# A change to a kernel

A Trainium2 kernel in raw Bass. Each change is traced through the code before it is run; then its result is given, and at the end why.

## The inputs

From the reference program:

~~~python
kernel_name = 'mk_gnn_ffn_d2_gnn_r32_0a91ad'
~~~

The reference program's inputs, by name, type and shape:

~~~text
x: float32 [3125, 256]
src: int32 [50000]
dst: int32 [50000]
edge_type_16: int32 [50000]
L0_gnn_W_self: float32 [3, 256, 256]
L0_gnn_W_neigh: float32 [3, 256, 256]
L0_gnn_bias: float32 [3, 256]
L0_ffn_gamma: float32 [256]
L0_ffn_beta: float32 [256]
L0_ffn_Wr: float32 [256, 8]
L0_ffn_br: float32 [8]
L0_ffn_W1: float32 [8, 256, 512]
L0_ffn_b1: float32 [8, 512]
L0_ffn_W2: float32 [8, 512, 256]
L0_ffn_b2: float32 [8, 256]
L1_gnn_relvectors: float32 [16, 256]
L1_gnn_w_ih: float32 [768, 256]
L1_gnn_w_hh: float32 [768, 256]
L1_gnn_b_ih: float32 [768]
L1_gnn_b_hh: float32 [768]
L1_ffn_gate_w: float32 [256, 16]
L1_ffn_gate_b: float32 [16]
L1_ffn_w1: float32 [16, 256, 512]
L1_ffn_b1: float32 [16, 512]
L1_ffn_w2: float32 [16, 512, 256]
L1_ffn_b2: float32 [16, 256]
L1_ffn_gamma: float32 [256]
L1_ffn_beta: float32 [256]
~~~

## The kernel

This version passes the check below. Parts that the changes do not touch are left out, as marked.

~~~python
from contextlib import ExitStack, contextmanager
import numpy as np
import concourse.bass as bass
from concourse import mybir
F32 = mybir.dt.float32
F16 = mybir.dt.float16
I32 = mybir.dt.int32
ALU = mybir.AluOpType
ACT = mybir.ActivationFunctionType
AX = mybir.AxisListType
P = 128
N_NODES = 3125
D = 256
KD = D // P
N_EDGES = 50000
N_REL = 16
NT = -(-N_NODES // P)
NP = NT * P
LAST = N_NODES - (NT - 1) * P
ET = -(-N_EDGES // P)
# ... lines 21 to 28 stand in the diff
LAYERS = 3
# ... lines 30 to 37 stand in the diff
    pass
class Plan:
    pass
def max_tiles(experts):
    return 2 * NP // P + experts
@contextmanager
def semaphores(nc, tag):
    held = []
    def sem(name):
        held.append(nc.alloc_semaphore(tag + name))
        return held[-1]
    yield sem
    nc.clear_and_free_semaphores(held)
    nc.all_engine_barrier()
def at_start(k):
    return isinstance(k, int) and k == 0
def tile_loop(engine, step):
    step(0, 0)
    step(0, 1)
    with engine.Fori(1, NT // 2) as k:
        step(k, 0)
        step(k, 1)
    step(NT // 2, 0)
def rows(t):
    return bass.ds(t * P, P)
def uses(b):
    return NT // 2 + (1 - b)
# ... lines 65 to 98 stand in the diff
        with nc.Block() as block:
            @block.sync
            def _(sp):
                sp.wait_ge(padded, 1)
                for a, n in enumerate(names):
                    sp.dma_start(raw[:, a, 0:FG, :], ins[n][0:FG * P * P].rearrange(
                        "(g p e) -> p g e", g=FG, p=P)).then_inc(loaded, 16)
                    sp.dma_start(raw[0:REST, a, FG, :], ins[n][FG * P * P:FULL_ET * P].rearrange(
                        "(p e) -> p e", e=P)).then_inc(loaded, 16)
                    sp.dma_start(raw[REST:REST + 1, a, FG, 0:EDGE_TAIL], ins[n][FULL_ET * P:N_EDGES].rearrange(
# ... lines 109 to 152 stand in the diff
                nc.vector.scalar_tensor_tensor(inside[:], ps_low[:], last_node[:, 0:1], key[:], ALU.is_le, ALU.mult)
                dve.drain()
                nc.vector.scalar_tensor_tensor(key[:], inside[:], -1000.0, number[:], ALU.mult, ALU.add)
                dve.drain()
                nc.vector.tensor_reduce(left[:], key[:], AX.X, ALU.min)
                dve.drain()
                nc.vector.tensor_scalar(col[:, 0:1], left[:], 1000.0, float(ET - 1), ALU.add, ALU.min)
                nc.vector.scalar_tensor_tensor(key[:], number[:], 1.0, inside[:], ALU.add, ALU.mult)
                dve.drain()
                nc.vector.tensor_reduce(after[:], key[:], AX.X, ALU.max)
                dve.drain()
                nc.vector.scalar_tensor_tensor(left[:], col[:, 0:1], -1.0, after[:], ALU.mult, ALU.add)
                dve.drain()
                nc.vector.tensor_scalar(left_i[:], left[:], -1.0, None, ALU.add)
                dve.drain()
                nc.vector.tensor_scalar(left_i[:], left_i[:], 1, None, ALU.arith_shift_right)
                dve.drain()
                nc.vector.tensor_scalar(col[:, 1:2], left_i[:], 1.0, 1.0, ALU.max, ALU.add).then_inc(counted, 1)
# ... lines 171 to 209 stand in the diff
                sp.wait_ge(zeroed, 1)
                sp.dma_start(dr.x0[0:N_NODES, :], ins["x"]).then_inc(filled, 16)
                sp.dma_start(dr.x0[N_NODES:NP, :], zeros[0:NP - N_NODES, :]).then_inc(filled, 16)
                with sp.Fori(0, dr.slots.shape[0] // P) as q:
                    sp.dma_start(dr.slots[rows(q), :], zeros[:]).then_inc(filled, 16)
                sp.wait_ge(filled, 16 * (2 + dr.slots.shape[0] // P))
# ... lines 216 to 239 stand in the diff
                nc.vector.reciprocal(degree[:], degree[:])
                dve.drain()
                nc.vector.tensor_tensor(cst.inv_deg[:], degree[:], some[:], ALU.mult)
# ... lines 243 to 280 stand in the diff
    nc.vector.bn_aggr(small[:, 6:8], small[:, 0:6])
    dve.drain()
    nc.vector.tensor_scalar(small[:, 8:9], small[:, 7:8], EPS, None, ALU.add).then_inc(var_ready, 1)
    dve.wait_ge(std_ready, count)
    nc.vector.reciprocal(small[:, 10:11], small[:, 9:10])
    dve.drain()
    return nc.vector.tensor_scalar(out, src, small[:, 6:7], small[:, 10:11], ALU.subtract, ALU.mult)
def project(nc, ins, cst, dr, layer, source, parts):
    norm = layer == 0
    with ExitStack() as ctx:
        tag = f"proj{layer}_"
        sb = lambda n, s, d=F32: ctx.enter_context(nc.sbuf_tensor(tag + n, s, d))
        sem = ctx.enter_context(semaphores(nc, tag))
# ... lines 294 to 301 left out
        ps_t = [ctx.enter_context(nc.psum_tensor(tag + f"ps_t{b}", [P, KD, P], F32)) for b in range(2)]
        ps_o = [ctx.enter_context(nc.psum_tensor(tag + f"ps_o{b}", [P, 2 * D], F32)) for b in range(2)]
# ... lines 304 to 307 left out
        turned, hT_ready, product = sem("turned"), sem("hT_ready"), sem("product")
        hi_ready, rest_ready, own_ready, lo_ready = sem("hi_ready"), sem("rest_ready"), sem("own_ready"), sem("lo_ready")
        with nc.Block() as block:
            @block.sync
            def _(sp):
# ... lines 313 to 316 left out
                def step(k, b):
                    t = k * 2 + b
                    if not at_start(k):
                        sp.wait_ge(normed if norm else turned, t - 1)
                    sp.dma_start(h[b][:], source[rows(t), :]).then_inc(h_loaded[b], 16)
                tile_loop(sp, step)
            @block.tensor
            def _(pe):
                pe.wait_ge(w_loaded, 16 * (2 * KD + 1))
                def step(k, b):
                    t = k * 2 + b
                    if norm:
                        pe.wait_ge(normed, t + 1)
                    else:
                        pe.wait_ge(h_loaded[b], (k + 1) * 16)
                    for c in range(KD):
                        last = nc.tensor.transpose(ps_t[b][:, c, :], hn[b][:, c * P:(c + 1) * P], cst.ident[:])
                    last.then_inc(turned, 1)
                    pe.wait_ge(hT_ready, t + 1)
                    if not at_start(k):
                        pe.wait_ge(own_ready, t - 1)
                    for c in range(KD):
                        last = nc.tensor.matmul(ps_o[b][:], hT[b][:, c, :], weights[:, c, :],
                                                start=c == 0, stop=c == KD - 1)
                    last.then_inc(product, 1)
                tile_loop(pe, step)
            @block.scalar
            def _(act):
                def step(k, b):
                    t = k * 2 + b
                    if norm:
                        act.wait_ge(var_ready, t + 1)
                        nc.scalar.activation(small[:, 9:10], small[:, 8:9], ACT.Sqrt).then_inc(std_ready, 1)
                    act.wait_ge(turned, t + 1)
                    nc.scalar.copy(hT[b][:], ps_t[b][:]).then_inc(hT_ready, 1)
                    act.wait_ge(product, t + 1)
                    nc.scalar.copy(parts[:, bass.ds(t, 1), 0:D].rearrange("p a d -> p (a d)"),
                                   ps_o[b][:, D:2 * D]).then_inc(hi_ready, 1)
                tile_loop(act, step)
            @block.vector
            def _(dve):
                def load_norm(k, b):
                    t = k * 2 + b
                    dve.wait_ge(h_loaded[b], (k + 1) * 16)
                    if not at_start(k):
                        dve.wait_ge(turned, t - 1)
                    normalize(nc, dve, hn[b][:], h[b][:], small, var_ready, std_ready, t + 1).then_inc(normed, 1)
                def step(k, b):
                    t = k * 2 + b
                    if norm:
                        load_norm(k, b)
                    dve.wait_ge(product, t + 1)
                    dve.wait_ge(hi_ready, t + 1)
                    if not at_start(k):
                        dve.wait_ge(lo_ready, t - 1)
                    nc.vector.tensor_tensor(rest[b][:], ps_o[b][:, D:2 * D],
                                            parts[:, bass.ds(t, 1), 0:D].rearrange("p a d -> p (a d)"),
                                            ALU.subtract).then_inc(rest_ready, 1)
                    if not at_start(k):
                        dve.wait_ge(stored[b], k * 16)
                    dve.wait_ge(w_loaded, 16 * (2 * KD + 1))
                    nc.vector.tensor_tensor(own[b][:], ps_o[b][:, 0:D], bias[:], ALU.add).then_inc(own_ready, 1)
# ... lines 379 to 381 left out
                def step(k, b):
                    t = k * 2 + b
                    pool.wait_ge(rest_ready, t + 1)
                    nc.gpsimd.tensor_tensor(parts[:, bass.ds(t, 1), D:2 * D].rearrange("p a d -> p (a d)"),
                                            rest[b][:], cst.lo_scale[:], ALU.mult).then_inc(lo_ready, 1)
                    pool.wait_ge(own_ready, t + 1)
                    pool.dma_start(dr.own[rows(t), :], own[b][:]).then_inc(stored[b], 16)
# ... lines 389 to 391 left out
def aggregate(nc, ins, cst, dr, tag, parts, target, relu=False, residual=None, relations=False):
    with ExitStack() as ctx:
        sb = lambda n, s, d=F32: ctx.enter_context(nc.sbuf_tensor(tag + n, s, d))
        sem = ctx.enter_context(semaphores(nc, tag))
        own = [sb(f"own{b}", [P, D]) for b in range(2)]
        before = [sb(f"before{b}", [P, D]) for b in range(2)] if residual is not None else None
        total = [sb(f"total{b}", [P, D]) for b in range(2)]
        out = [sb(f"out{b}", [P, D]) for b in range(2)]
        ps = [ctx.enter_context(nc.psum_tensor(tag + f"ps{b}", [P, 2 * D], F32)) for b in range(2)]
        loaded = [sem(f"loaded{b}") for b in range(2)]
        stored = [sem(f"stored{b}") for b in range(2)]
        summed, taken, ready, rel_ready = sem("summed"), sem("taken"), sem("ready"), sem("rel_ready")
        if relations:
# ... lines 405 to 407 left out
            ps_rel = [ctx.enter_context(nc.psum_tensor(tag + f"ps_rel{b}", [N_REL, BANK], F32)) for b in range(2)]
            v_loaded, rel_copied, rel_turned = sem("v_loaded"), sem("rel_copied"), sem("rel_turned")
        per_tile = 1 + (residual is not None)
        with nc.Block() as block:
            @block.sync
            def _(sp):
# ... lines 414 to 416 left out
                def step(k, b):
                    t = k * 2 + b
                    if not at_start(k):
                        sp.wait_ge(ready, t - 1)
                    sp.dma_start(own[b][:], dr.own[rows(t), :]).then_inc(loaded[b], 16)
                    if residual is not None:
                        sp.dma_start(before[b][:], residual[rows(t), :]).then_inc(loaded[b], 16)
                tile_loop(sp, step)
            @block.tensor
            def _(pe):
                if relations:
                    pe.wait_ge(v_loaded, 16)
                def step(k, b):
                    t = k * 2 + b
                    if relations:
                        pe.wait_ge(rel_copied, t + 1)
                        nc.tensor.transpose(ps_rel[b][:, 0:P], rel_in[b][:], cst.ident[:]).then_inc(rel_turned, 1)
                    if not at_start(k):
                        pe.wait_ge(taken, t - 1)
                    for s in range(NT):
                        last = nc.tensor.matmul(ps[b][:], cst.counts[:, bass.ds(t, 1), s, :].rearrange("p a n -> p (a n)"),
                                                parts[:, s, :], start=s == 0, stop=s == NT - 1 and not relations,
                                                skip_group_check=True)
                    if relations:
                        pe.wait_ge(rel_ready, t + 1)
                        last = nc.tensor.matmul(ps[b][:, 0:D], rel_T[b][:], vectors[:], start=False, stop=True,
                                                skip_group_check=True)
                    last.then_inc(summed, 1)
                tile_loop(pe, step)
            @block.scalar
            def _(act):
                def step(k, b):
                    t = k * 2 + b
                    if relations:
                        if not at_start(k):
                            act.wait_ge(rel_turned, t - 1)
                        nc.scalar.copy(rel_in[b][:], cst.rel_count[:, bass.ds(t, 1), 0:N_REL].rearrange(
                            "p a r -> p (a r)")).then_inc(rel_copied, 1)
                        act.wait_ge(rel_turned, t + 1)
                        if not at_start(k):
                            act.wait_ge(summed, t - 1)
                        nc.scalar.copy(rel_T[b][:], ps_rel[b][:, 0:P]).then_inc(rel_ready, 1)
# ... lines 459 to 461 left out
            def _(dve):
                def step(k, b):
                    t = k * 2 + b
                    dve.wait_ge(summed, t + 1)
                    if not at_start(k):
                        dve.wait_ge(stored[b], k * 16)
                    if relations:
                        nc.vector.tensor_copy(total[b][:], ps[b][:, 0:D])
                        dve.drain()
                        nc.vector.scalar_tensor_tensor(out[b][:], ps[b][:, D:2 * D], 1.0 / LO_SCALE, total[b][:],
                                                       ALU.mult, ALU.add).then_inc(taken, 1)
# ... lines 473 to 475 left out
                    nc.vector.scalar_tensor_tensor(total[b][:], ps[b][:, D:2 * D], 1.0 / LO_SCALE, total[b][:],
                                                   ALU.mult, ALU.add).then_inc(taken, 1)
                    dve.drain()
                    dve.wait_ge(loaded[b], (k + 1) * (16 * per_tile))
                    last = nc.vector.scalar_tensor_tensor(out[b][:], total[b][:], cst.inv_deg[:, bass.ds(t, 1)], own[b][:],
                                                          ALU.mult, ALU.add)
                    if relu:
                        dve.drain()
                        last = nc.vector.tensor_scalar(out[b][:], out[b][:], 0.0, None, ALU.max)
                    if residual is not None:
                        dve.drain()
                        last = nc.vector.tensor_tensor(out[b][:], out[b][:], before[b][:], ALU.add)
# ... lines 488 to 491 left out
                def step(k, b):
                    t = k * 2 + b
                    pool.wait_ge(taken if relations else ready, t + 1)
                    pool.dma_start(target[rows(t), :], out[b][:]).then_inc(stored[b], 16)
# ... lines 496 to 498 left out
def route(nc, cst, dr, tag, source, experts, router, router_bias, gamma, beta, tokens, plan):
    norms = 2 if gamma is not None else 1
    with ExitStack() as ctx:
        sb = lambda n, s, d=F32: ctx.enter_context(nc.sbuf_tensor(tag + n, s, d))
        sem = ctx.enter_context(semaphores(nc, tag))
        pb = lambda n, s: ctx.enter_context(nc.psum_tensor(tag + n, s, F32))
        E = experts
        weights = sb("router", [P, KD, E])
        bias = sb("bias", [P, E])
        scale, shift = (sb("gamma", [P, D]), sb("beta", [P, D])) if gamma is not None else (None, None)
# ... lines 509 to 518 left out
        key = sb("key", [P, NT, E])
# ... lines 520 to 523 left out
        upto = sb("upto", [P, E, NT])
        tiles = sb("tiles", [P, E])
        tiles_i = sb("tiles_i", [P, E], I32)
        ends = sb("ends", [P, E])
        ones = sb("ones_e", [P, E])
        base = sb("base", [P, E])
# ... lines 530 to 534 left out
        w_loaded, consts = sem("w_loaded"), sem("consts")
        loaded = [sem(f"loaded{b}") for b in range(2)]
        var_ready, std_ready, normed, kept = sem("var_ready"), sem("std_ready"), sem("normed"), sem("kept")
        turned, xT_ready, scored, logit_ready = sem("turned"), sem("xT_ready"), sem("scored"), sem("logit_ready")
# ... lines 539 to 542 left out
        with nc.Block() as block:
# ... lines 544 to 550 left out
                def step(k, b):
                    t = k * 2 + b
                    if not at_start(k):
                        sp.wait_ge(normed, t - 1)
                    sp.dma_start(x[b][:], source[rows(t), :]).then_inc(loaded[b], 16)
# ... lines 556 to 558 left out
                def step(k, b):
                    t = k * 2 + b
                    for n in range(norms):
                        act.wait_ge(var_ready, t * norms + n + 1)
                        nc.scalar.activation(small[:, 9:10], small[:, 8:9], ACT.Sqrt).then_inc(std_ready, 1)
                    act.wait_ge(turned, t + 1)
                    nc.scalar.copy(xT[b][:], ps_t[b][:]).then_inc(xT_ready, 1)
# ... lines 566 to 569 left out
            def _(pe):
                pe.wait_ge(w_loaded, 16 * n_w)
                def step(k, b):
                    t = k * 2 + b
                    pe.wait_ge(normed, t + 1)
                    for c in range(KD):
                        last = nc.tensor.transpose(ps_t[b][:, c, :], xn[b][:, c * P:(c + 1) * P], cst.ident[:])
                    last.then_inc(turned, 1)
                    pe.wait_ge(xT_ready, t + 1)
                    if not at_start(k):
                        pe.wait_ge(logit_ready, t - 1)
                    for c in range(KD):
                        last = nc.tensor.matmul(ps_l[b][:, 0:E], xT[b][:, c, :], weights[:, c, :],
                                                start=c == 0, stop=c == KD - 1)
                    last.then_inc(scored, 1)
# ... lines 585 to 678 left out
                def step(k, b):
                    t = k * 2 + b
                    pool.wait_ge(normed, t + 1)
                    nc.gpsimd.tensor_copy(tokens[:, bass.ds(t, 1), :].rearrange("p a d -> p (a d)"),
                                          xn[b][:]).then_inc(kept, 1)
# ... lines 684 to 691 left out
def run_experts(nc, cst, dr, tag, experts, w1, b1, w2, b2, function, plan):
    with ExitStack() as ctx:
        sb = lambda n, s, d=F32: ctx.enter_context(nc.sbuf_tensor(tag + n, s, d))
        sem = ctx.enter_context(semaphores(nc, tag))
        pb = lambda n, s: ctx.enter_context(nc.psum_tensor(tag + n, s, F32))
        E = experts
# ... lines 698 to 721 left out
        with nc.Block() as block:
# ... lines 723 to 753 left out
            def _(pe):
# ... lines 755 to 762 left out
                def step(e, k, b, start, end):
                    with pe.Fori(start, end) as q:
                        pe.wait_ge(w_loaded[b], k * 32 + 32)
                        pe.wait_ge(xT_ready, q + 1)
                        for c in range(KH):
                            for i in range(KD):
                                last = nc.tensor.matmul(ps_h[c][:, 0:P], up[b][:, i, c * P:(c + 1) * P], xT[:, i, :],
# ... lines 770 to 773 left out
                        for c in range(KH):
                            pe.wait_ge(hT_ready, q * KH + (c + 1))
                            last = nc.tensor.matmul(ps_y[:, 0:D], hT[:, c, :], down[b][:, c, :],
# ... lines 777 to 784 left out
                def step(e, k, b, start, end):
                    with act.Fori(start, end) as q:
                        for c in range(KH):
                            act.wait_ge(h_ready, q * KH + (c + 1))
                            nc.scalar.activation(hT[:, c, :], ps_h[c][:, 0:P], function,
                                                 bias=b1_col[:, bass.ds(e * KH + c, 1)]).then_inc(hT_ready, 1)
# ... lines 791 to 797 left out
                def step(e, k, b, start, end):
                    with dve.Fori(start, end) as q:
                        dve.wait_ge(x_turned, q + 2)
                        nc.vector.tensor_copy(xT[:], ps_x[:]).then_inc(xT_ready, 1)
                        dve.wait_ge(y_product, q + 1)
                        dve.wait_ge(y_free, q + 1)
                        nc.vector.tensor_tensor(y[:], ps_y[:, 0:D], b2_all[:, bass.ds(e, 1), :].rearrange(
                            "p a d -> p (a d)"), ALU.add).then_inc(y_ready, 1)
                expert_loop(dve, step)
def combine(nc, cst, dr, tag, plan, source, target, parts=None, normed_out=None, tokens=None, gamma=None, beta=None,
            output=None):
    final = output is not None
    with ExitStack() as ctx:
        sb = lambda n, s, d=F32: ctx.enter_context(nc.sbuf_tensor(tag + n, s, d))
        sem = ctx.enter_context(semaphores(nc, tag))
# ... lines 813 to 819 left out
        scale, shift = (sb("gamma", [P, D]), sb("beta", [P, D])) if final else (None, None)
        w_loaded = sem("w_loaded")
        loaded = [sem(f"loaded{b}") for b in range(2)]
# ... lines 823 to 827 left out
        with nc.Block() as block:
# ... lines 829 to 859 left out
            def _(pool):
                for t in range(NT):
# ... lines 862 to 864 left out
                    for c in range(2):
                        pool.indirect_dma_start(y[b][c][:], None, dr.slots,
                                                bass.IndirectOffsetOnAxis(ap=plan.slot[c][:, t:t + 1], axis=0)).then_inc(got[b], 16)
            @block.scalar
            def _(act):
                def step(k, b):
                    t = k * 2 + b
                    act.wait_ge(var_ready, t + 1)
                    nc.scalar.activation(small[:, 9:10], small[:, 8:9], ACT.Sqrt).then_inc(std_ready, 1)
                    if not final:
                        act.wait_ge(ready, t + 1)
                        nc.scalar.copy(parts[:, bass.ds(t, 1), 0:D].rearrange("p a d -> p (a d)"), hn[b][:]).then_inc(hi_ready, 1)
                        act.wait_ge(rest_ready, t + 1)
                        nc.scalar.activation(parts[:, bass.ds(t, 1), D:2 * D].rearrange("p a d -> p (a d)"), rest[b][:],
                                             ACT.Copy, scale=LO_SCALE).then_inc(lo_ready, 1)
                tile_loop(act, step)
            @block.vector
            def _(dve):
                if final:
                    dve.wait_ge(w_loaded, 32)
                def step(k, b):
# ... lines 886 to 889 left out
                    nc.vector.scalar_tensor_tensor(mixed[b][:], y[b][1][:], plan.weight[1][:, bass.ds(t, 1)], mixed[b][:],
                                                   ALU.mult, ALU.add).then_inc(taken, 1)
                    dve.drain()
                    dve.wait_ge(loaded[b], k * 16 + 16)
                    if not at_start(k):
                        dve.wait_ge(stored[b], k * (16 * stores))
                    if final:
# ... lines 897 to 905 left out
                        nc.vector.tensor_tensor(out[b][:], mixed[b][:], x[b][:], ALU.add).then_inc(ready, 1)
# ... lines 907 to 916 left out
def gru(nc, ins, cst, dr, sums, states, source, target):
    G = 3 * D
    with ExitStack() as ctx:
        sb = lambda n, s, d=F32: ctx.enter_context(nc.sbuf_tensor("gru_" + n, s, d))
        sem = ctx.enter_context(semaphores(nc, "gru_"))
# ... lines 922 to 927 left out
        before = [sb(f"before{b}", [P, D]) for b in range(2)]
# ... lines 929 to 939 left out
        loaded = [sem(f"loaded{b}") for b in range(2)]
        stored = [sem(f"stored{b}") for b in range(2)]
        turned, xT_ready, product = sem("turned"), sem("xT_ready"), sem("product")
# ... lines 943 to 945 left out
        with nc.Block() as block:
            @block.sync
            def _(sp):
# ... lines 949 to 952 left out
                def step(k, b):
                    t = k * 2 + b
                    if not at_start(k):
                        sp.wait_ge(ready, t - 1)
                    sp.dma_start(x[b][0][:], sums[rows(t), :]).then_inc(loaded[b], 16)
                    sp.dma_start(x[b][1][:], states[rows(t), :]).then_inc(loaded[b], 16)
                    sp.dma_start(before[b][:], source[rows(t), :]).then_inc(loaded[b], 16)
                tile_loop(sp, step)
            @block.tensor
            def _(pe):
                pe.wait_ge(w_loaded, 64)
                n = 0
                for i in range(2):
                    for g in range(GC):
                        if n >= 2:
                            pe.wait_ge(w_ready, n - 1)
                        for c in range(KD):
                            last = nc.tensor.transpose(ps_t[n % 2][:, 0, c, :], w_rows[:, i, g, c * P:(c + 1) * P], cst.ident[:])
                        last.then_inc(w_turned, 1)
                        n += 1
                pe.wait_ge(w_ready, 2 * GC)
                def step(k, b):
                    t = k * 2 + b
                    pe.wait_ge(loaded[b], k * 48 + 48)
                    for i in range(2):
                        for c in range(KD):
                            last = nc.tensor.transpose(ps_t[b][:, i, c, :], x[b][i][:, c * P:(c + 1) * P], cst.ident[:])
                    last.then_inc(turned, 1)
# ... lines 981 to 987 left out
                    for i in range(2):
                        for c in range(KD):
                            last = nc.tensor.matmul(ps_n[b][:, i, :], xT[b][:, i, c, :], wT[:, i, c, 2 * D:G],
                                                    start=c == 0, stop=c == KD - 1)
                    last.then_inc(product, 1)
                tile_loop(pe, step)
            @block.scalar
            def _(act):
                n = 0
                for i in range(2):
                    for g in range(GC):
                        act.wait_ge(w_turned, n + 1)
                        nc.scalar.copy(wT[:, i, :, g * P:(g + 1) * P], ps_t[n % 2][:, 0]).then_inc(w_ready, 1)
                        n += 1
                def step(k, b):
                    t = k * 2 + b
                    act.wait_ge(turned, t + 1)
                    nc.scalar.copy(xT[b][:], ps_t[b][:]).then_inc(xT_ready, 1)
                    act.wait_ge(pre_ready, t + 1)
                    nc.scalar.activation(gate[b][:], pre[b][:], ACT.Sigmoid).then_inc(gate_ready, 1)
                    act.wait_ge(cand_ready, t + 1)
                    nc.scalar.activation(new[b][:], cand[b][:], ACT.Tanh).then_inc(new_ready, 1)
                tile_loop(act, step)
            @block.vector
            def _(dve):
                dve.wait_ge(w_loaded, 64)
                nc.vector.tensor_tensor(both[:], bias[:, 0, 0:2 * D], bias[:, 1, 0:2 * D], ALU.add)
                dve.drain()
                def step(k, b):
                    t = k * 2 + b
                    dve.wait_ge(product, t + 1)
                    nc.vector.tensor_tensor(pre[b][:], ps_g[b][:], both[:], ALU.add).then_inc(pre_ready, 1)
                    nc.vector.tensor_tensor(hidden[b][:], ps_n[b][:, 1, :], bias[:, 1, 2 * D:G], ALU.add)
                    nc.vector.tensor_tensor(cand[b][:], ps_n[b][:, 0, :], bias[:, 0, 2 * D:G], ALU.add)
# ... lines 1022 to 1025 left out
                    nc.vector.tensor_tensor(cand[b][:], cand[b][:], hidden[b][:], ALU.add).then_inc(cand_ready, 1)
# ... lines 1027 to 1030 left out
                    nc.vector.tensor_tensor(cand[b][:], new[b][:], before[b][:], ALU.add)
# ... lines 1032 to 1034 left out
                    nc.vector.tensor_tensor(out[b][:], hidden[b][:], cand[b][:], ALU.add).then_inc(ready, 1)
# ... lines 1036 to 1038 left out
                def step(k, b):
                    t = k * 2 + b
                    pool.wait_ge(ready, t + 1)
                    pool.dma_start(target[rows(t), :], out[b][:]).then_inc(stored[b], 16)
# ... lines 1043 to 1045 left out
def four_blocks(nc, ins, out):
    scratch = lambda n, r, c=D: nc.dram_tensor(n, [r, c], F32, kind="Internal").ap()
    dr = Scratch()
    dr.x0, dr.x1, dr.x2, dr.x3 = (scratch(f"x{i}", NP) for i in range(4))
    dr.h1, dr.h2 = scratch("h1", NP), scratch("h2", NP)
    dr.own, dr.hn, dr.red = scratch("own", NP), scratch("hn", NP), scratch("red", NP)
    dr.slots = scratch("slots", (max_tiles(16) + 1) * P)
    with ExitStack() as ctx:
        sb = lambda n, s, d=F32: ctx.enter_context(nc.sbuf_tensor(n, s, d))
        cst = Resident()
        cst.ident, cst.ones, cst.before = sb("ident", [P, P]), sb("ones", [P, P]), sb("before", [P, P])
        cst.lo_scale = sb("lo_scale", [P, D])
        with ExitStack() as graph:
            gb = lambda n, s, d=F32: graph.enter_context(nc.sbuf_tensor(n, s, d))
            cst.counts = gb("counts", [P, NT, NT, P], F16)
            cst.rel_count = gb("rel_count", [P, NT, N_REL + 1])
            cst.inv_deg = gb("inv_deg", [P, NT])
# ... lines 1063 to 1070 stand in the diff
                sources, targets = (dr.x0, dr.h1, dr.h2), (dr.h1, dr.h2, dr.x1)
                for layer in range(LAYERS):
                    project(nc, ins, cst, dr, layer, sources[layer], parts)
                    last = layer == LAYERS - 1
                    aggregate(nc, ins, cst, dr, f"agg{layer}_", parts, targets[layer], relu=not last,
                              residual=dr.x0 if last else None)
            def plan_for(stack, tag, experts):
                pb = lambda n, s, d=F32: stack.enter_context(nc.sbuf_tensor(tag + n, s, d))
                plan = Plan()
                plan.weight = [pb(f"weight{c}", [P, NT]) for c in range(2)]
                plan.slot = [pb(f"slot{c}", [P, NT], I32) for c in range(2)]
                plan.starts, plan.ends = pb("starts", [1, experts], I32), pb("ends", [1, experts], I32)
                return plan
            E0 = ins["L0_ffn_Wr"].shape[1]
            with ExitStack() as mix:
# ... lines 1086 to 1091 left out
                with nc.sbuf_tensor("parts_rel", [P, NT, 2 * D], F16) as parts:
# ... lines 1093 to 1096 left out
        with ExitStack() as mix:
            plan = plan_for(mix, "mix1_", E1)
            tokens = mix.enter_context(nc.sbuf_tensor("tokens1", [P, NT, D], F32))
# ... lines 1100 to 1118 left out
~~~

## The check

Each version is built for the chip and then run in the instruction-level simulator with its race detector on. The run must end, and the outputs must be finite and agree with the reference within bounds. A version can fail by a data race, a semaphore race, a deadlock, NaN or inf, wrong values, a read of memory that it has not written, or a refusal by the build. The simulator fills memory that was never written with NaN and refuses most reads of bytes that still belong to an earlier tile.

## Change 1, to the kernel above

~~~diff
--- before.py
+++ after.py
@@ -21,8 +21,10 @@
 EG = 4
 FULL_ET = N_EDGES // P
 EDGE_TAIL = N_EDGES - FULL_ET * P
-TT = 32
-MID = NP // 2
+WIN = 32
+WT = P // WIN
+NW = NP // WIN
+ETP = ET + 5
 NOWHERE = 4000
 HID = 512
 KH = HID // P
@@ -30,8 +32,6 @@
 EPS = 1e-5
 LO_SCALE = 2048.0
 BANK = 512
-CHUNKS = BANK // P
-NBANKS = -(-NT // CHUNKS)
 class Scratch:
     pass
 class Resident:
@@ -65,34 +65,34 @@
 def index_edges(nc, ins, cst, dr):
     with ExitStack() as ctx:
         sb = lambda n, s, d=F32: ctx.enter_context(nc.sbuf_tensor(n, s, d))
-        sem = ctx.enter_context(semaphores(nc, "graph_"))
-        raw = sb("edges_raw", [P, 3, EG, P], I32)
-        val = sb("edges_val", [P, 3, EG, P])
+        sem = ctx.enter_context(semaphores(nc, "edge_"))
+        free = cst.counts[:].rearrange("p t s n -> p (t s n)").bitcast(I32)
+        words = EG * P
+        columns = lambda first, n: free[:, first * words:(first + n) * words].rearrange("p (a g e) -> p a g e", a=n, g=EG)
+        raw, part, val = columns(0, 3), columns(3, 4), columns(7, 4).bitcast(F32)
+        rel = sb("edges_rel", [P, EG * P])
+        rel_no = sb("rel_no", [P, N_REL])
         low = sb("dst_low", [P, EG])
         high = sb("dst_high", [P, EG])
-        diag = sb("range_diag", [P, 2, EG, P])
-        ones = sb("range_ones", [P, TT])
-        upto = sb("range_upto", [TT, TT])
-        number = sb("range_number", [TT, EG * P])
-        first_node = sb("first_node", [TT, 1])
-        last_node = sb("last_node", [TT, 1])
-        inside = sb("range_inside", [TT, EG * P])
-        key = sb("range_key", [TT, EG * P])
-        after = sb("range_after", [TT, 1])
-        left = sb("range_left", [TT, 1])
-        left_i = sb("range_left_i", [TT, 1], I32)
-        col = sb("range_col", [TT, 3])
-        ps_edges = ctx.enter_context(nc.psum_tensor("ps_edges", [P, 3, EG * P], F32))
-        ps_low = ctx.enter_context(nc.psum_tensor("ps_low", [TT, EG * P], F32))
-        ps_high = ctx.enter_context(nc.psum_tensor("ps_high", [TT, EG * P], F32))
-        ps_before = ctx.enter_context(nc.psum_tensor("ps_before", [TT, BANK], F32))
-        ps_tab = ctx.enter_context(nc.psum_tensor("ps_tab", [TT, BANK], F32))
-        padded, loaded, consts = sem("edge_padded"), sem("edge_loaded"), sem("edge_consts")
-        valued, ranged = sem("edge_valued"), sem("edge_ranged")
-        turned, copied = sem("edge_turned"), sem("edge_copied")
-        spread, counted = sem("edge_spread"), sem("edge_counted")
-        summed, tabled = sem("edge_summed"), sem("edge_tabled")
-        turned_tab = sem("edge_turned_tab")
+        diag = columns(11, 2).bitcast(F32)
+        number = sb("range_number", [P, EG * P])
+        first_node = sb("first_node", [P, 1])
+        last_node = sb("last_node", [P, 1])
+        inside = sb("range_inside", [P, EG * P])
+        key = sb("range_key", [P, EG * P])
+        after = sb("range_after", [P, 1])
+        left = sb("range_left", [P, 1])
+        left_i = sb("range_left_i", [P, 1], I32)
+        col = sb("range_col", [P, 3])
+        ps_edges = ctx.enter_context(nc.psum_tensor("ps_edges", [P, 4, EG * P], F32))
+        ps_low = ctx.enter_context(nc.psum_tensor("ps_low", [P, EG * P], F32))
+        ps_high = ctx.enter_context(nc.psum_tensor("ps_high", [P, EG * P], F32))
+        ps_before = ctx.enter_context(nc.psum_tensor("ps_before", [P, BANK], F32))
+        ps_tab = ctx.enter_context(nc.psum_tensor("ps_tab", [P, BANK], F32))
+        padded, loaded, consts = sem("padded"), sem("loaded"), sem("consts")
+        valued, ranged = sem("valued"), sem("ranged")
+        turned, spread, counted = sem("turned"), sem("spread"), sem("counted")
+        summed, tabled, turned_tab = sem("summed"), sem("tabled"), sem("turned_tab")
         names = ("src", "dst", "edge_type_16")
         FG = FULL_ET // P
         REST = FULL_ET - FG * P
@@ -109,44 +109,57 @@
                         "(p e) -> p e", p=1)).then_inc(loaded, 16)
             @block.gpsimd
             def _(pool):
+                iota = lambda out, pattern, base, step: nc.gpsimd.iota(
+                    out, pattern, base=base, channel_multiplier=step, allow_small_or_imprecise_dtypes=True)
                 nc.gpsimd.memset(raw[:, :, FG, :], NOWHERE).then_inc(padded, 1)
-                nc.gpsimd.memset(ones[:], 1.0)
-                nc.gpsimd.memset(upto[:], 1.0)
                 nc.gpsimd.memset(cst.ident[:], 0.0)
                 nc.gpsimd.memset(cst.ones[:], 1.0)
                 nc.gpsimd.memset(cst.before[:], 1.0)
                 nc.gpsimd.memset(cst.lo_scale[:], LO_SCALE)
-                nc.gpsimd.iota(cst.node_of[:], [[1, NP]], base=-MID, channel_multiplier=0,
-                               allow_small_or_imprecise_dtypes=True)
-                nc.gpsimd.iota(number[:], [[1, EG * P]], base=0, channel_multiplier=0,
-                               allow_small_or_imprecise_dtypes=True)
-                nc.gpsimd.iota(first_node[:], [[0, 1]], base=-MID, channel_multiplier=P,
-                               allow_small_or_imprecise_dtypes=True)
-                nc.gpsimd.iota(last_node[:], [[0, 1]], base=P - 1 - MID, channel_multiplier=P,
-                               allow_small_or_imprecise_dtypes=True)
+                nc.gpsimd.memset(cst.win_node[:], -2.0 * NOWHERE)
                 pool.drain()
                 nc.gpsimd.affine_select(out=cst.ident[:], in_=cst.ident[:], compare_op=ALU.not_equal, fill=1.0,
                                         base=0, pattern=[[-1, P]], channel_multiplier=1)
                 nc.gpsimd.affine_select(out=cst.before[:], in_=cst.before[:], compare_op=ALU.is_gt, fill=0.0,
                                         base=0, pattern=[[1, P]], channel_multiplier=-1)
-                nc.gpsimd.affine_select(out=upto[:], in_=upto[:], compare_op=ALU.is_gt, fill=0.0,
-                                        base=0, pattern=[[1, TT]], channel_multiplier=-1).then_inc(consts, 1)
+                iota(cst.place_no[:], [[1, NT * WIN]], 0, 0)
+                iota(cst.win_lo[:], [[P, NW]], 0, 0)
+                iota(cst.tile_node[:], [[P, NT]], 0, 0)
+                for q in range(WT):
+                    iota(cst.win_node[:, q, q * WIN:(q + 1) * WIN], [[1, WIN]], q * WIN, 0)
+                iota(rel_no[:], [[1, N_REL]], 0, 0)
+                iota(number[:], [[1, EG * P]], 0, 0)
+                iota(first_node[:], [[0, 1]], 0, WIN)
+                iota(last_node[:], [[0, 1]], WIN - 1, WIN).then_inc(consts, 1)
             @block.vector
             def _(dve):
+                nc.vector.memset(cst.is_rel[:], 1.0)
                 dve.wait_ge(loaded, 16 * 9)
-                nc.vector.tensor_scalar(val[:, 0:2], raw[:, 0:2], -float(MID), None, ALU.add)
-                nc.vector.tensor_copy(val[:, 2], raw[:, 2]).then_inc(valued, 1)
-                dve.drain()
-                nc.vector.tensor_reduce(low[:], val[:, 1], AX.X, ALU.min)
-                nc.vector.tensor_reduce(high[:], val[:, 1], AX.X, ALU.max)
+                bits, wbits = P.bit_length() - 1, WIN.bit_length() - 1
+                shift = (ALU.logical_shift_right, ALU.logical_shift_left)
+                nc.vector.tensor_copy(val[:, 2], raw[:, 1])
+                nc.vector.tensor_scalar(part[:, 0], raw[:, 0], P - 1, None, ALU.bitwise_and)
+                nc.vector.tensor_scalar(part[:, 1], raw[:, 1], wbits, bits, *shift)
+                nc.vector.tensor_scalar(part[:, 2], raw[:, 0], bits, wbits, *shift)
+                nc.vector.tensor_scalar(part[:, 3], raw[:, 1], WIN - 1, None, ALU.bitwise_and)
+                nc.vector.tensor_copy(val[:, 3], raw[:, 2])
+                dve.drain()
+                nc.vector.tensor_tensor(val[:, 0], part[:, 0], part[:, 1], ALU.add)
+                nc.vector.tensor_tensor(val[:, 1], part[:, 2], part[:, 3], ALU.add).then_inc(valued, 1)
+                nc.vector.tensor_reduce(low[:], val[:, 2], AX.X, ALU.min)
+                nc.vector.tensor_reduce(high[:], val[:, 2], AX.X, ALU.max)
+                dve.drain()
                 dve.wait_ge(consts, 1)
-                dve.drain()
                 for side, v in enumerate((low, high)):
                     for g in range(EG):
                         last = nc.vector.tensor_scalar(diag[:, side, g, :], cst.ident[:], v[:, g:g + 1], None, ALU.mult)
                 last.then_inc(ranged, 1)
                 dve.wait_ge(turned, 1)
-                nc.vector.tensor_copy(cst.edge[:], ps_edges[:]).then_inc(copied, 1)
+                nc.vector.tensor_copy(rel[:], ps_edges[:, 3])
+                nc.vector.tensor_copy(cst.edge[:], ps_edges[:, 0:3])
+                dve.drain()
+                nc.vector.tensor_tensor(cst.is_rel[:, :, 0:N_REL], rel[:, 0:ETP].unsqueeze(2).to_broadcast([P, ETP, N_REL]),
+                                        rel_no[:].unsqueeze(1).to_broadcast([P, ETP, N_REL]), ALU.is_equal)
                 dve.wait_ge(spread, 1)
                 nc.vector.tensor_scalar(key[:], ps_high[:], first_node[:, 0:1], None, ALU.is_ge)
                 dve.drain()
@@ -171,39 +184,55 @@
                 dve.wait_ge(summed, 1)
                 nc.vector.tensor_copy(col[:, 2:3], ps_before[:, 0:1]).then_inc(tabled, 1)
                 dve.wait_ge(turned_tab, 1)
-                nc.vector.tensor_copy(cst.ranges[:], ps_tab[0:3, 0:TT])
+                nc.vector.tensor_copy(cst.ranges[:], ps_tab[0:3, 0:P])
             @block.tensor
             def _(pe):
                 pe.wait_ge(consts, 1)
                 pe.wait_ge(valued, 1)
-                for a in range(3):
+                for a in range(4):
                     for g in range(EG):
                         last = nc.tensor.transpose(ps_edges[:, a, g * P:(g + 1) * P], val[:, a, g, :], cst.ident[:])
                 last.then_inc(turned, 1)
                 pe.wait_ge(ranged, 1)
                 for side, ps in enumerate((ps_low, ps_high)):
                     for g in range(EG):
-                        last = nc.tensor.matmul(ps[:, g * P:(g + 1) * P], ones[:], diag[:, side, g, :],
+                        last = nc.tensor.matmul(ps[:, g * P:(g + 1) * P], cst.ones[:], diag[:, side, g, :],
                                                 start=True, stop=True)
                 last.then_inc(spread, 1)
                 pe.wait_ge(counted, 1)
-                nc.tensor.matmul(ps_before[:, 0:1], upto[:], col[:, 1:2], start=True, stop=True).then_inc(summed, 1)
+                nc.tensor.matmul(ps_before[:, 0:1], cst.before[:], col[:, 1:2], start=True, stop=True).then_inc(summed, 1)
                 pe.wait_ge(tabled, 1)
-                nc.tensor.transpose(ps_tab[0:3, 0:TT], col[:], cst.ident[0:TT, 0:TT]).then_inc(turned_tab, 1)
+                nc.tensor.transpose(ps_tab[0:3, 0:P], col[:], cst.ident[:]).then_inc(turned_tab, 1)
 def build_counts(nc, ins, cst, dr):
     with ExitStack() as ctx:
         sb = lambda n, s, d=F32: ctx.enter_context(nc.sbuf_tensor(n, s, d))
         sem = ctx.enter_context(semaphores(nc, "graph_"))
-        is_src = [sb(f"is_src{h}", [P, NP], F16) for h in range(2)]
-        is_dst = [sb(f"is_dst{h}", [P, P], F16) for h in range(2)]
-        is_rel = [sb(f"is_rel{h}", [P, N_REL + 1], F16) for h in range(2)]
+        PLACES = NT * WIN
+        is_place = [sb(f"is_place{h}", [P, PLACES], F16) for h in range(2)]
+        is_lo = [sb(f"is_lo{h}", [P, P], F16) for h in range(2)]
+        is_node = [sb(f"is_node{h}", [P, P], F16) for h in range(2)]
         zeros = sb("zeros", [P, D])
         degree = sb("degree", [P, NT])
         some = sb("degree_some", [P, NT])
-        acc = ctx.enter_context(nc.psum_tensor("ps_counts", [P, NBANKS * BANK], F32))
-        acc_rel = ctx.enter_context(nc.psum_tensor("ps_rel", [P, BANK], F32))
-        hot, spent, moved = sem("hot"), sem("hot_spent"), sem("counts_moved")
+        acc = [[ctx.enter_context(nc.psum_tensor(f"ps_counts{b}_{i}", [P, BANK], F32)) for i in range(2)] for b in range(2)]
+        acc_rel = [ctx.enter_context(nc.psum_tensor(f"ps_rel{b}", [P, BANK], F32)) for b in range(2)]
+        SPLIT = ((0, BANK), (BANK, PLACES))
+        MOVES = len(SPLIT)
+        hot, spent, moved, rel_moved = sem("hot"), sem("spent"), sem("moved"), sem("rel_moved")
         zeroed, filled = sem("zeroed"), sem("filled")
+        def window(engine, t, q):
+            w = bass.ds(t * WT + q, 1)
+            return (engine.value_load(cst.ranges[0:1, w], min_val=0, max_val=ET - 1),
+                    engine.value_load(cst.ranges[1:2, w], min_val=2, max_val=ET),
+                    engine.value_load(cst.ranges[2:3, w], min_val=0, max_val=NW * ET))
+        def node_tiles(engine, step):
+            with engine.Fori(0, NT // 2) as k:
+                step(k * 2, 0)
+                step(k * 2 + 1, 1)
+            step(NT - 1, 0)
+        def edge_no(first, n, h):
+            return nc.s_assert_within(first + n * 2 + h, 0, ETP - 1,
+                                      skip_runtime_bounds_check_because="edge tiles end below")
         with nc.Block() as block:
             @block.sync
             def _(sp):
@@ -216,24 +245,22 @@
             @block.vector
             def _(dve):
                 nc.vector.memset(zeros[:], 0.0).then_inc(zeroed, 1)
-                for h in range(2):
-                    nc.vector.memset(is_rel[h][:, N_REL:], 1.0)
-                with dve.Fori(0, NT) as t:
-                    first = dve.value_load(cst.ranges[0:1, bass.ds(t, 1)], min_val=0, max_val=ET - 1)
-                    pairs = dve.value_load(cst.ranges[1:2, bass.ds(t, 1)], min_val=2, max_val=ET)
-                    done = dve.value_load(cst.ranges[2:3, bass.ds(t, 1)], min_val=0, max_val=NT * ET)
-                    with dve.Fori(0, pairs) as n:
-                        for h in range(2):
-                            j = nc.s_assert_within(first + n * 2 + h, 0, EG * P - 1,
-                                                   skip_runtime_bounds_check_because="edge tiles end below")
-                            dve.wait_ge(spent, (done + n) * 2 + h + 1)
-                            nc.vector.tensor_scalar(is_src[h][:], cst.node_of[:], cst.edge[:, 0, bass.ds(j, 1)],
-                                                    None, ALU.is_equal)
-                            nc.vector.tensor_scalar(is_dst[h][:], cst.node_of[:, bass.ds(t * P, P)],
-                                                    cst.edge[:, 1, bass.ds(j, 1)], None, ALU.is_equal)
-                            nc.vector.tensor_scalar(is_rel[h][:, 0:N_REL], cst.node_of[:, MID:MID + N_REL],
-                                                    cst.edge[:, 2, bass.ds(j, 1)], None, ALU.is_equal).then_inc(hot, 1)
-                dve.wait_ge(moved, (NBANKS + 1) * (NT + 1))
+                def step(t, b):
+                    for q in range(WT):
+                        first, pairs, done = window(dve, t, q)
+                        w = bass.ds(t * WT + q, 1)
+                        with dve.Fori(0, pairs) as n:
+                            for h in range(2):
+                                j = bass.ds(edge_no(first, n, h), 1)
+                                dve.wait_ge(spent, (done + n) * 2 + h + 1)
+                                nc.vector.tensor_scalar(is_place[h][:], cst.place_no[:], cst.edge[:, 1, j],
+                                                        None, ALU.is_equal)
+                                nc.vector.tensor_scalar(is_lo[h][:], cst.place_no[:, 0:P], cst.win_lo[:, w],
+                                                        cst.edge[:, 0, j], ALU.add, ALU.is_equal)
+                                nc.vector.tensor_scalar(is_node[h][:], cst.win_node[:, q, :], cst.tile_node[:, bass.ds(t, 1)],
+                                                        cst.edge[:, 2, j], ALU.add, ALU.is_equal).then_inc(hot, 1)
+                node_tiles(dve, step)
+                dve.wait_ge(rel_moved, NT + 2)
                 nc.vector.tensor_scalar(degree[:], cst.rel_count[:, :, N_REL], 1.0, None, ALU.max)
                 nc.vector.tensor_scalar(some[:], cst.rel_count[:, :, N_REL], 1.0, None, ALU.min)
                 dve.drain()
@@ -243,38 +270,40 @@
             @block.tensor
             def _(pe):
                 pe.sem_inc(spent, 2)
-                def edge_tile(t, done, n, h, first):
+                def edge_tile(q, b, first, done, n, h, start):
                     pe.wait_ge(hot, (done + n) * 2 + h + 1)
-                    for c in range(NT):
-                        if first and c % CHUNKS == 0:
-                            pe.wait_ge(moved, t * (NBANKS + 1) + (c // CHUNKS + 1))
-                        nc.tensor.matmul(acc[:, c * P:(c + 1) * P], is_src[h][:, c * P:(c + 1) * P], is_dst[h][:],
-                                         start=first and c % CHUNKS == 0, stop=True, skip_group_check=True)
-                    if first:
-                        pe.wait_ge(moved, (t + 1) * (NBANKS + 1))
-                    nc.tensor.matmul(acc_rel[:, 0:N_REL + 1], is_dst[h][:], is_rel[h][:], start=first, stop=True,
-                                     skip_group_check=True).then_inc(spent, 1)
-                with pe.Fori(0, NT) as t:
-                    pairs = pe.value_load(cst.ranges[1:2, bass.ds(t, 1)], min_val=2, max_val=ET)
-                    done = pe.value_load(cst.ranges[2:3, bass.ds(t, 1)], min_val=0, max_val=NT * ET)
-                    edge_tile(t, done, 0, 0, True)
-                    edge_tile(t, done, 0, 1, False)
-                    with pe.Fori(1, pairs) as n:
-                        edge_tile(t, done, n, 0, False)
-                        edge_tile(t, done, n, 1, False)
+                    for i, (lo, hi) in enumerate(SPLIT):
+                        nc.tensor.matmul(acc[q % 2][i][:, 0:hi - lo], is_lo[h][:], is_place[h][:, lo:hi],
+                                         start=start, stop=True, skip_group_check=True)
+                    nc.tensor.matmul(acc_rel[b][:, 0:N_REL + 1], is_node[h][:],
+                                     cst.is_rel[:, bass.ds(edge_no(first, n, h), 1), :].rearrange("p a r -> p (a r)"),
+                                     start=start and q == 0, stop=True, skip_group_check=True).then_inc(spent, 1)
+                def step(t, b):
+                    pe.wait_ge(rel_moved, t + 1)
+                    for q in range(WT):
+                        first, pairs, done = window(pe, t, q)
+                        pe.wait_ge(moved, (t * WT + q) * MOVES + MOVES)
+                        edge_tile(q, b, first, done, 0, 0, True)
+                        edge_tile(q, b, first, done, 0, 1, False)
+                        with pe.Fori(1, pairs) as n:
+                            edge_tile(q, b, first, done, n, 0, False)
+                            edge_tile(q, b, first, done, n, 1, False)
+                node_tiles(pe, step)
             @block.scalar
             def _(act):
-                act.sem_inc(moved, NBANKS + 1)
-                with act.Fori(0, NT) as t:
-                    pairs = act.value_load(cst.ranges[1:2, bass.ds(t, 1)], min_val=2, max_val=ET)
-                    done = act.value_load(cst.ranges[2:3, bass.ds(t, 1)], min_val=0, max_val=NT * ET)
-                    act.wait_ge(spent, (done + pairs) * 2 + 2)
-                    row = cst.counts[:, bass.ds(t, 1), :, :].rearrange("p a s n -> p (a s n)")
-                    for b in range(NBANKS):
-                        lo, hi = b * BANK, min((b + 1) * BANK, NP)
-                        nc.scalar.copy(row[:, lo:hi], acc[:, lo:hi]).then_inc(moved, 1)
+                act.sem_inc(moved, MOVES * 2)
+                act.sem_inc(rel_moved, 2)
+                def step(t, b):
+                    for q in range(WT):
+                        first, pairs, done = window(act, t, q)
+                        act.wait_ge(spent, (done + pairs) * 2 + 2)
+                        at = slice(q * WIN, (q + 1) * WIN)
+                        for i, (lo, hi) in enumerate(SPLIT):
+                            nc.scalar.copy(cst.counts[:, bass.ds(t, 1), lo // WIN:hi // WIN, at].rearrange("p a s n -> p (a s) n"),
+                                           acc[q % 2][i][:, 0:hi - lo].rearrange("p (s n) -> p s n", n=WIN)).then_inc(moved, 1)
                     nc.scalar.copy(cst.rel_count[:, bass.ds(t, 1), :].rearrange("p a r -> p (a r)"),
-                                   acc_rel[:, 0:N_REL + 1]).then_inc(moved, 1)
+                                   acc_rel[b][:, 0:N_REL + 1]).then_inc(rel_moved, 1)
+                node_tiles(act, step)
 def normalize(nc, dve, out, src, small, var_ready, std_ready, count):
     nc.vector.bn_stats(small[:, 0:6], src)
     dve.drain()
@@ -1063,8 +1092,12 @@
             with ExitStack() as edges:
                 eb = lambda n, s, d=F32: edges.enter_context(nc.sbuf_tensor(n, s, d))
                 cst.edge = eb("edge", [P, 3, EG * P])
-                cst.node_of = eb("node_of", [P, NP], F16)
-                cst.ranges = eb("ranges", [3, TT], I32)
+                cst.is_rel = eb("is_rel", [P, ETP, N_REL + 1], F16)
+                cst.place_no = eb("place_no", [P, NT * WIN], F16)
+                cst.win_lo = eb("win_lo", [P, NW])
+                cst.tile_node = eb("tile_node", [P, NT])
+                cst.win_node = eb("win_node", [P, WT, P], F16)
+                cst.ranges = eb("ranges", [3, P], I32)
                 index_edges(nc, ins, cst, dr)
                 build_counts(nc, ins, cst, dr)
             with nc.sbuf_tensor("parts", [P, NT, 2 * D], F16) as parts:
~~~

### Trace

1. The hunks in order.
 - Constants: `TT`, `MID`, `CHUNKS`, `NBANKS` go. `WIN=32`, `WT=4`, `NW=100`, `ETP=396` come in (NT=25, NP=3200, ET=391).
 - `index_edges` buffers: `raw`, `part`, `val`, `diag` become views of `cst.counts`; range tables grow from 32 to 128 partitions; `ps_edges` goes from 3 to 4 banks; `copied` is removed.
 - Pool constants: `place_no`, `win_lo`, `tile_node`, `win_node`, `rel_no`.
 - Vector: bit fields of the edges, `rel`, `cst.is_rel`.
 - Tensor: 4 transposed arrays, `cst.ones` and `cst.before` as operands, a 128-column `ps_tab`.
 - `build_counts`: `acc` as 2x2 banks, `acc_rel` as 2 banks, new `rel_moved`, windows of 32 nodes, and loops over tile pairs plus a tail.
 - `four_blocks`: new residents, `ranges` `[3, P]`.

2. Do the aliases fit and stay apart? `counts` holds 25*25*128 = 80000 F16 = 40000 words per partition. `columns(0,3)`, `(3,4)`, `(7,4)`, `(11,2)` occupy words 0 to 6655 in disjoint ranges of 512-word blocks. Nothing writes `counts` as counts until `build_counts`, after the block and the `nc.all_engine_barrier()` of `semaphores`. There the scalar copies cover every t, s and n, so no residue is left.

3. Space. Residents: 160000 + 1700 + 100 + 1536 + 1024 + 6144 + 13464 + 1600 + 400 + 100 + 1024 + 512 = 187604 bytes. `index_edges` adds about 8.3 KB, giving about 196000; `build_counts` adds about 5.5 KB. The Trainium skill's SBUF page leaves about 208 KiB (212992 bytes), so over 16 KB remains. PSUM in `index_edges` is 4+1+1+1+1 = 8 banks, exactly the eight of the PSUM page; `build_counts` uses 4+2 = 6.

4. Does the new encoding give the old matrix? `val[:,0]` = (src & 127) + ((dst>>5)<<7), `val[:,1]` = ((src>>7)<<5) + (dst & 31), `val[:,2]` = dst, `val[:,3]` = type. `is_lo` tests `place_no[0:P] + win_lo[w]` = m + 128w against the first, so a match means src low bits m and window w. `is_place` tests 0..799 against the second. Their product has rows src low and columns s*32 + (dst & 31). The copy goes to `counts[:, t, lo//32:hi//32, q*32:(q+1)*32]`: s 0..15 from 512 columns, s 16..24 from 288. Node src p, dst n: the layout `aggregate` reads. Integers to 799 are exact in F16; sums to 12799 are exact in the engine's fp32.

5. Padding. `NOWHERE` 4000 has window 125 and place 31*32+0 = 992, so it matches neither w up to 99 nor a place up to 799. `win_node` is -8000 outside window q, a multiple of 4 and so exact in F16; adding at most 3072 leaves it negative. Padding matches no node either.

6. Are the bit instructions legal? `part` and `raw` are I32, and the pairs of `logical_shift_right` and `logical_shift_left` take integer immediates. Two bit ops share an instruction, with no arithmetic mixed in; the sum is a separate `tensor_tensor` after `dve.drain()`. `val[:,2]` is reduced after that same drain, and `low`/`high` have a further drain before use as scalars. `valued` is on the last of the `val` writes in a FIFO engine.

7. Pool constants. `memset(cst.win_node)` precedes `pool.drain()`, and the four `iota` calls write into it afterwards. `consts` is on the last `iota`. Could an earlier Pool result be late? Each core takes instructions in order and the GPSIMD page of the Trainium skill completes the last only when all eight cores are done, so earlier ones are done too. Both the vector and tensor queues wait on `consts`.

8. `is_rel`. It is memset to 1.0, then columns 0:16 are rewritten by a broadcast compare of `rel[:,0:396]` with `rel_no`. `rel` is copied from `ps_edges[:,3]`, then drained. The output's shape is [128,396,16] with row step 17, three dimensions. Column 16 stays 1.0, which gives the degree. The tensor engine reads it only in the next function.

9. Ranges by hand. An ordinary window with 5 tiles: left=5, (5-1)>>1 = 2, pairs = 3, six tiles. An empty window: min 0, first = min(1000,390) = 390, after 0, left -390, shift negative, pairs = 2, tiles 390..393. With an odd span of three or more ending at 391, the last is 391. The bound `ETP-1` = 395 covers all, and `rel`, `edge` are written there. Tile 390 has high 4000, so windows 98 and 99 include it harmlessly. Windows 100 to 127 only follow in the strict prefix of `cst.before` (m > p), so they do not disturb `done` for w below 100. All 128 rows of `col` are written before the transpose to `ps_tab[0:3, 0:P]`.

10. Hot buffers. Edge number i = (done+n)*2+h. The vector engine waits for `spent` i+1 with 2 given at the start, so i-1 completions, meaning tiles 0..i-2 are done; buffer h was last used by i-2. The tensor engine waits for `hot` i+1, set by the third compare. `spent` sits on the last matmul, and the TensorE page states that matmuls complete in order. The first trip i=0 waits for 1 and has 2.

11. Windows. With W = 4t+q, the tensor engine waits `moved` at 2W+2. The start value is 4: W=0 needs 2, W=1 needs 4, W=2 needs 6, so window 0's two copies. Parity W%2 equals q%2. The last, W=99, needs 200 = 4 + 2*98, window 97's copies. The scalar engine waits `spent` at (done+pairs)*2+2, all tiles of the window. So no bank is read and written together.

12. `acc_rel`. Tile t waits `rel_moved` t+1 with 2 at the start: t=2 needs tile 0's copy. The tail `step(NT-1, 0)` has t=24, even, b=0. `start and q == 0` clears only on the first matmul of a tile; windows 1 to 3 add. Each group owns its bank, so the clear reaches no other group. The final vector wait is 27 = 2+25, matched exactly; the old `moved` wait goes with it. Does anything wait on `copied`? The diff removes its only shown increment and no printed wait names it.

13. Operands. Two pointer scalars in `is_lo` are `win_lo` and `edge`, both F32; in `is_node`, `tile_node` and `edge`, both F32. The Vector page requires one dtype for both, and that holds. Matmul moving widths are 512, 288 and 17, within one bank; all F16.

14. Registers: each engine loads three values for each of 12 unrolled windows. How the builder releases registers is not printed, and the Trainium skill does not say how many there are. Uses of removed names in left-out lines cannot be read either. Neither carries a finding.

15. Weighing: no fault was found in values, counts or space. The riskiest new access is the `raw`/`val`/`diag` aliasing of `cst.counts`, closed by the disjoint `columns` ranges and the barrier in `semaphores` before the first scalar copy. Next is the reuse of `acc[q % 2]`, closed by `pe.wait_ge(moved, (t * WT + q) * MOVES + MOVES)`. The forecast is that the version passes, with register pressure in the build as the leftover risk.

Verdict before the run: it passes the check (chance of passing: 83 in 100).

### Result

The version passed the check.

## Why change 1 passed

A near version failed with a data race:

~~~text
RaceCondition: Single-core race (core 0)
READ(counts) without proper synchronization with prior op WRITE(counts) which is DVE instruction #3, but this READ is only synchronized with DVE instructions through #0.
Prior Instruction I-91 : DVE TensorScalarPtr out=[dt.int32@counts_set+1536:[[40000, 128], [1, 512]]] in=[dt.int32@counts_set:[[40000, 128], [1, 512]], 127] op0=AluOpType.bitwise_and reverse0=False op1=AluOpType.bypass reverse1=False apply_transpose=False is_tensor_scalar_addr=False is_scalar_tensor_tensor=False is_tensor_tensor_scan=False negate_second_output=False 
[cut]
~~~

From that version to this one:

~~~diff
--- before.py
+++ after.py
@@ -144,4 +144,5 @@
                 nc.vector.tensor_scalar(part[:, 3], raw[:, 1], WIN - 1, None, ALU.bitwise_and)
                 nc.vector.tensor_copy(val[:, 3], raw[:, 2])
+                dve.drain()
                 nc.vector.tensor_tensor(val[:, 0], part[:, 0], part[:, 1], ALU.add)
                 nc.vector.tensor_tensor(val[:, 1], part[:, 2], part[:, 3], ALU.add).then_inc(valued, 1)
@@ -157,4 +158,5 @@
                 nc.vector.tensor_copy(rel[:], ps_edges[:, 3])
                 nc.vector.tensor_copy(cst.edge[:], ps_edges[:, 0:3])
+                dve.drain()
                 nc.vector.tensor_tensor(cst.is_rel[:, :, 0:N_REL], rel[:, 0:ETP].unsqueeze(2).to_broadcast([P, ETP, N_REL]),
                                         rel_no[:].unsqueeze(1).to_broadcast([P, ETP, N_REL]), ALU.is_equal)
~~~

The easiest break is between the bit fields and their sums. `part[:, 0]` to `part[:, 3]` are written by Vector instructions, and `val[:, 0]` and `val[:, 1]` add them on the same engine. The `dve.drain()` before the sums keeps this right.

The near version lacks that line, and also the drain between the copy into `rel` and the `is_rel` compare, which the message does not concern. Its message names the prior write as I-91: the `bitwise_and` with 127 into `counts_set+1536`. That is `part[:, 0]`, because `columns(3, 4)` starts at 3 × 512 words. The reader is cut from the message; the only printed line that reads `part[:, 0]` is `nc.vector.tensor_tensor(val[:, 0], part[:, 0], part[:, 1], ALU.add)`.

The deciding rule follows from the message and that line: to the checker, program order on DVE does not synchronise a read with an earlier DVE write. The Trainium skill's VectorE page agrees that the automatic DRAIN does not make a same-engine read-after-write safe; its PSUM page says a drain instruction waits for the engine to go fully idle.

The VectorE page also says one intervening DVE op removed the stale reads it measured. Here four instructions stand between the write that the message names, `part[:, 0]`, and that sum. The checker still refuses the pair; what a chip would read there was not run.

The trace in hindsight. The forecast was right. Step 6 decided it: it places the sum "after `dve.drain()`", the line whose absence the near version's message reports. Step 8 likewise notes the other missing drain, after the copy into `rel`. Step 15 ranks the `counts` aliasing first instead; its ranges do stay apart, words 0 to 6655, but that is not what the near version broke.

The recount agrees: 187604 bytes resident and 12799 as the largest sum. `moved` 200 is 4 + 2 × 98, and `rel_moved` 27 is 2 + 25. 

Step 14 left register use and unseen names open. The pass settles both for this build. Step 7 closes the Pool order by an inference from the GPSIMD page, and the simulator pass does not settle that for a chip.

To carry over. When one vector computation is split into several instructions that pass intermediates through SBUF, check for a drain or wait between the last write and the first read, even on the same engine and with other instructions between.
